# GpSimd preparation of the two-part expert tokens in `attend`: staging through a scratch buffer with a combined copy count

A Trainium2 kernel in raw Bass, reviewed for correctness before it was run.

## The reference

~~~python
import numpy as np
import jax
import jax.numpy as jnp
def _softmax(x, axis=-1):
    return jax.nn.softmax(x, axis=axis)
def _gelu(x):
    return jax.nn.gelu(x, approximate=True)
def _silu(x):
    return jax.nn.silu(x)
def _sigmoid(x):
    return jax.nn.sigmoid(x)
def _layernorm(x, axis=-1, eps=1e-05):
    m = jnp.mean(x, axis=axis, keepdims=True)
    v = jnp.var(x, axis=axis, keepdims=True)
    return (x - m) / jnp.sqrt(v + eps)
def _scatter_add(tgt, idx, src, axis=0):
    return tgt.at[idx].add(src)
def _segment_sum(src, seg, n):
    return jax.ops.segment_sum(src, seg, n)
kernel_name = 'mk_seq_preln_d1_jaxref_r4_4c3b13'
def setup_inputs(seed: int=0):
    np.random.seed(seed)
    _w = jnp.asarray
    def _L0_attn_setup():
        import jax, jax.numpy as jnp
        import numpy as np
        B, L, D = (8, 1024, 256)
        EPS = 1e-05
        key = jax.random.key(seed)
        ks = jax.random.split(key, 8)
        s = 0.02
        return {'x': jax.random.normal(ks[0], (B, L, D), dtype=jnp.float32), 'decay': jnp.full((D,), 0.9, dtype=jnp.float32), 'Wr': jax.random.normal(ks[1], (D, D), dtype=jnp.float32) * s, 'br': jnp.zeros((D,), dtype=jnp.float32), 'Wg': jax.random.normal(ks[2], (D, D), dtype=jnp.float32) * s, 'bg': jnp.zeros((D,), dtype=jnp.float32), 'Wo': jax.random.normal(ks[3], (D, D), dtype=jnp.float32) * s, 'bo': jnp.zeros((D,), dtype=jnp.float32), 'ln_w': jnp.ones((D,), dtype=jnp.float32), 'ln_b': jnp.zeros((D,), dtype=jnp.float32)}
    _L0_attn_in = _L0_attn_setup()
    def _L0_ffn_setup():
        import jax, jax.numpy as jnp
        import numpy as np
        NUM_HEADS = 16
        TOP_K = 2
        key = jax.random.key(seed)
        ks = jax.random.split(key, 5)
        B, S, D, E = (4, 512, 256, 8)
        scale = 0.02
        return {'x': jax.random.normal(ks[0], (B, S, D), dtype=jnp.float32), 'W_qkv': jax.random.normal(ks[1], (D, 3 * D), dtype=jnp.float32) * scale, 'b_qkv': jnp.zeros((3 * D,), dtype=jnp.float32), 'W_gate': jax.random.normal(ks[2], (D, E), dtype=jnp.float32) * scale, 'b_gate': jnp.zeros((E,), dtype=jnp.float32), 'W_experts': jax.random.normal(ks[3], (E, D, D), dtype=jnp.float32) * scale, 'b_experts': jnp.zeros((E, D), dtype=jnp.float32)}
    _L0_ffn_in = _L0_ffn_setup()
    _d = {'L0_attn_x': _L0_attn_in['x'], 'L0_attn_decay': _L0_attn_in['decay'], 'L0_attn_Wr': _L0_attn_in['Wr'], 'L0_attn_br': _L0_attn_in['br'], 'L0_attn_Wg': _L0_attn_in['Wg'], 'L0_attn_bg': _L0_attn_in['bg'], 'L0_attn_Wo': _L0_attn_in['Wo'], 'L0_attn_bo': _L0_attn_in['bo'], 'L0_attn_ln_w': _L0_attn_in['ln_w'], 'L0_attn_ln_b': _L0_attn_in['ln_b'], 'L0_ffn_W_qkv': _L0_ffn_in['W_qkv'], 'L0_ffn_b_qkv': _L0_ffn_in['b_qkv'], 'L0_ffn_W_gate': _L0_ffn_in['W_gate'], 'L0_ffn_b_gate': _L0_ffn_in['b_gate'], 'L0_ffn_W_experts': _L0_ffn_in['W_experts'], 'L0_ffn_b_experts': _L0_ffn_in['b_experts']}
    _x0 = _d['L0_attn_x']
    _d['L0_attn_x'] = jax.random.normal(jax.random.fold_in(jax.random.key(seed), 1), (4, 2048, 256), dtype=_x0.dtype)
    del _x0
    return _d
def reference(L0_attn_x, L0_attn_decay, L0_attn_Wr, L0_attn_br, L0_attn_Wg, L0_attn_bg, L0_attn_Wo, L0_attn_bo, L0_attn_ln_w, L0_attn_ln_b, L0_ffn_W_qkv, L0_ffn_b_qkv, L0_ffn_W_gate, L0_ffn_b_gate, L0_ffn_W_experts, L0_ffn_b_experts):
    def _L0_attn_ref(x, decay, Wr, br, Wg, bg, Wo, bo, ln_w, ln_b):
        import jax, jax.numpy as jnp
        import numpy as np
        B, L, D = (8, 1024, 256)
        EPS = 1e-05
        b, l, d = x.shape
        decay_factor = jax.nn.sigmoid(decay)
        one_minus = 1.0 - decay_factor
        z = jax.nn.sigmoid(jnp.einsum('bld,ed->ble', x, Wg) + bg)
        x_t_first = jnp.moveaxis(x, 1, 0)
        z_t_first = jnp.moveaxis(z, 1, 0)
        def step(h, inp):
            x_t, z_t = inp
            pred_x = h @ Wr.T + br
            error = x_t - pred_x
            h_new = decay_factor * h + one_minus * (z_t * error)
            return (h_new, h_new)
        h0 = jnp.zeros((b, d), dtype=x.dtype)
        _, ys = jax.lax.scan(step, h0, (x_t_first, z_t_first))
        y = jnp.moveaxis(ys, 0, 1)
        mean = jnp.mean(y, axis=-1, keepdims=True)
        var = jnp.mean(jnp.square(y - mean), axis=-1, keepdims=True)
        y = (y - mean) * jax.lax.rsqrt(var + EPS) * ln_w + ln_b
        return jnp.einsum('bld,ed->ble', y, Wo) + bo
    def _L0_ffn_ref(x, W_qkv, b_qkv, W_gate, b_gate, W_experts, b_experts):
        import jax, jax.numpy as jnp
        import numpy as np
        NUM_HEADS = 16
        TOP_K = 2
        B, S, D = x.shape
        H = NUM_HEADS
        hd = D // H
        E = W_gate.shape[-1]
        qkv = (x @ W_qkv + b_qkv).reshape(B, S, 3, H, hd)
        q, k, v = (qkv[:, :, 0], qkv[:, :, 1], qkv[:, :, 2])
        attn = jnp.einsum('bqhd,bkhd->bhqk', q, k) / jnp.sqrt(jnp.asarray(hd, x.dtype))
        attn = jax.nn.softmax(attn, axis=-1)
        attn_out = jnp.einsum('bhqk,bkhd->bqhd', attn, v).reshape(B, S, D)
        gate = jax.nn.softmax(x @ W_gate + b_gate, axis=-1)
        top_g, top_i = jax.lax.top_k(gate, TOP_K)
        combine = jnp.sum(jax.nn.one_hot(top_i, E, dtype=x.dtype) * top_g[..., None], axis=2)
        expert_out = jnp.einsum('bsd,edf->bsef', x, W_experts) + b_experts
        moe_out = jnp.einsum('bsef,bse->bsf', expert_out, combine)
        return attn_out + moe_out
    x = L0_attn_x
    x = x + _L0_attn_ref(_layernorm(x, axis=-1), L0_attn_decay, L0_attn_Wr, L0_attn_br, L0_attn_Wg, L0_attn_bg, L0_attn_Wo, L0_attn_bo, L0_attn_ln_w, L0_attn_ln_b)
    x = x + _L0_ffn_ref(_layernorm(x, axis=-1), L0_ffn_W_qkv, L0_ffn_b_qkv, L0_ffn_W_gate, L0_ffn_b_gate, L0_ffn_W_experts, L0_ffn_b_experts)
    return x
_drawn_inputs = setup_inputs
def setup_inputs(seed=0):
    import zlib
    import numpy as np
    out = dict(_drawn_inputs(seed))
    spreads = {'L0_attn_decay': (0.8999999761581421, 0.2),
     'L0_attn_br': (0.0, 0.1),
     'L0_attn_bg': (0.0, 0.447),
     'L0_attn_bo': (0.0, 0.1),
     'L0_attn_ln_w': (1.0, 0.2),
     'L0_attn_ln_b': (0.0, 0.1),
     'L0_ffn_b_qkv': (0.0, 0.1),
     'L0_ffn_b_gate': (0.0, 0.1),
     'L0_ffn_b_experts': (0.0, 0.349)}
    factors = {}
    for name, (base, spread) in spreads.items():
        noise = np.random.default_rng([zlib.crc32(name.encode()), seed]).standard_normal(out[name].shape)
        drawn = base * np.exp(spread * noise) if base else spread * noise
        out[name] = jnp.asarray(drawn.astype(out[name].dtype))
    for name, factor in factors.items():
        out[name] = (out[name] * factor).astype(out[name].dtype)
    return out
~~~

## The kernel before

This version passed the check below.

Parts that the change does not touch are left out, as marked.

~~~python
from contextlib import ExitStack, nullcontext
import concourse.bass as bass
from concourse import mybir
F32 = mybir.dt.float32
F32R = mybir.dt.float32r
BF16 = mybir.dt.bfloat16
I32 = mybir.dt.int32
ALU = mybir.AluOpType
ACT = mybir.ActivationFunctionType
AX = mybir.AxisListType
P = 128
B, L, D = 4, 2048, 256
DH = D // P
T = B * L
TILES = T // P
EPS = 1e-5
SPAN = 512
SPANS = T // SPAN
STEPS = 32
CHUNKS = L // STEPS
LANES = B * CHUNKS
GL = LANES // 2
GB = B // 2
SWEEPS = 4
TOLERANCE = 2.0 ** -21
HEADS, HD = 16, 16
E, TOP_K = 8, 2
V_DECAY, V_BR, V_BG, V_LNW, V_LNB, V_BQ, V_BK = range(0, 14, 2)
NVEC = 14
# ... lines 30 to 38 left out
def statistics(nc, vec, own, s, sums, spread, n):
# ... lines 40 to 42 left out
    own.add(nc.vector.tensor_tensor(s["a"][:, 0:n], me, mo, ALU.add))
    own.add(nc.vector.tensor_tensor(s["b"][:, 0:n], me, mo, ALU.subtract))
    own.add(nc.vector.tensor_tensor(s["c"][:, 0:n], qe, qo, ALU.add))
    own.wait(vec)
# ... lines 47 to 71 left out
def normalise_and_gate(nc, k):
    X, gain, drive, vec_in = k["xy"], k["gain"], k["drive"], k["vec"]
    with ExitStack() as ctx:
        sem = lambda name: ctx.enter_context(nc.semaphore(name))
        sb = lambda name, shape, dt=F32: ctx.enter_context(nc.sbuf_tensor(name, shape, dt))
        ps = lambda name, shape, dt=F32: ctx.enter_context(nc.psum_tensor(name, shape, dt))
        PARTS = 8
        PT = TILES // PARTS
# ... lines 80 to 101 left out
        def _(vec):
# ... lines 103 to 113 left out
            def normalised(g, u):
                for j in range(4):
                    ins = nc.vector.tensor_scalar(xn[:, u, j, :], X[:, bass.ds(g * 4 + j, 1), :].rearrange("p o d -> p (o d)"),
                                                  s["mean"][:, bass.ds(g * 4 + j, 1)],
                                                  s["rstd"][:, bass.ds(g * 4 + j, 1)], ALU.subtract, ALU.mult)
                ins.then_inc(xn_ready, 1)
            def second_half(g, u):
                vec.wait_ge(xnT_psum, g + 1)
                nc.vector.tensor_copy(drive[:, 1, bass.ds(g * SPAN, SPAN)], xnT_ps[:, u, 1, :]).then_inc(xnT_ready, 1)
            def gain_and_drive(mine, g):
# ... lines 124 to 128 left out
                for m in range(DH):
                    mine.add(nc.vector.scalar_tensor_tensor(
                        out=drive[:, m, bass.ds(g * SPAN, SPAN)], in0=drive[:, m, bass.ds(g * SPAN, SPAN)],
                        scalar=vec_in[:, V_BR + m:V_BR + m + 1], in1=gain[:, m, bass.ds(g * SPAN, SPAN)],
                        op0=ALU.subtract, op1=ALU.mult))
            def body(g, u, is_first, is_last, ends):
                if not is_last:
# ... lines 136 to 193 left out
def sweep(nc, k, name, count, when=always, first=0):
# ... lines 195 to 197 left out
    gain = k["gain"][:].rearrange("p m (c s) -> p m c s", s=STEPS)
    at_step = lambda a, g, t: a[:, :, g * GL:(g + 1) * GL, bass.ds(t + first, 1)].rearrange("p m c o -> p m (c o)")
    S = STEPS - first
    with ExitStack() as ctx:
        sem = lambda n: ctx.enter_context(nc.semaphore(f"{name}_{n}"))
        sb = lambda n, shape, dt=F32: ctx.enter_context(nc.sbuf_tensor(f"{name}_{n}", shape, dt))
        ps = lambda n, shape, dt=F32: ctx.enter_context(nc.psum_tensor(f"{name}_{n}", shape, dt))
# ... lines 205 to 215 left out
        TURN = 2
        @block.vector
        def _(vec):
            with when(vec), vec.Fori(0, count) as n:
# ... lines 220 to 227 left out
                with vec.Fori(0, S) as t:
                    turn = Steps(own, n * (4 + TURN * S) + 4 + t * TURN)
                    for g in range(2):
# ... lines 231 to 236 left out
                        nc.vector.tensor_tensor(state[:, g, :, :], free[:, g, :, :], bent[:, g, :, :],
                                                ALU.subtract).then_inc(state_ready[g], 1)
                for g in range(2):
                    vec.wait_ge(state_ready[g], (n + 1) * (S + 1))
# ... lines 241 to 253 left out
        def _(act):
# ... lines 255 to 260 left out
            with when(act), act.Fori(0, count) as n:
# ... lines 262 to 264 left out
                with act.Fori(0, S) as t:
                    for g in range(2):
                        act.wait_ge(state_ready[g], n * (S + 1) + t + 2)
                        keep_state(g)
                        nc.scalar.copy(at_step(hist, g, t), state[:, g, :, :]).then_inc(stored[g], 1)
        @block.gpsimd
        def _(pool):
            with when(pool), pool.Fori(0, count) as n:
                with pool.Fori(0, S) as t:
                    for g in range(2):
                        for m in range(DH):
                            pool.wait_ge(kept_ready[g], (n * (S + 1) + t) * DH + m + 1)
                            ins = nc.gpsimd.tensor_tensor(free[:, g, m, :], kept[:, g, m, :], at_step(drive, g, t)[:, m, :], ALU.add)
                        ins.then_inc(free_ready[g], 1)
def prepare_sweeps(nc, k):
    with ExitStack() as ctx:
        wr_in = ctx.enter_context(nc.semaphore("wr_in"))
# ... lines 282 to 291 left out
def look_at_defect(nc, k):
    with ExitStack() as ctx:
        sem = lambda n: ctx.enter_context(nc.semaphore(f"defect_{n}"))
        sb = lambda n, shape, dt=F32: ctx.enter_context(nc.sbuf_tensor(f"defect_{n}", shape, dt))
        size, gap, wide = sb("size", [P, 2, DH, GL]), sb("gap", [P, 2, DH, GL]), sb("wide", [P, 2, DH, GL])
        most, bound, close, all_close = sb("most", [P, DH]), sb("bound", [P, DH]), sb("close", [P, 2, DH, GL]), sb("all_close", [P, 1])
        total = ctx.enter_context(nc.psum_tensor("defect_total", [P, 1], F32))
# ... lines 299 to 301 left out
        def _(vec):
# ... lines 303 to 308 left out
            for g in range(2):
                for m in range(DH):
                    mine.add(nc.vector.tensor_tensor(lanes_of(gap, g)[:, m, :, 1:CHUNKS],
                                                     lanes_of(k["state"], g)[:, m, :, 0:CHUNKS - 1],
                                                     lanes_of(k["start"], g)[:, m, :, 1:CHUNKS], ALU.subtract))
            mine.add(nc.vector.tensor_reduce(most[:], size[:].rearrange("p g m c -> p m g c"), AX.XY, ALU.max))
            mine.wait(vec)
# ... lines 316 to 329 left out
def project_states(nc, k):
    hist = k["xy"][:].rearrange("p t d -> p (t d)").rearrange("p (m t) -> p m t", m=DH)
    vec_in = k["vec"]
    SLOTS = 4
    with ExitStack() as ctx:
        sem = lambda n: ctx.enter_context(nc.semaphore(f"proj_{n}"))
        sb = lambda n, shape, dt=F32: ctx.enter_context(nc.sbuf_tensor(f"proj_{n}", shape, dt))
        ps = lambda n, shape, dt=F32: ctx.enter_context(nc.psum_tensor(f"proj_{n}", shape, dt))
# ... lines 338 to 361 left out
        def _(sp):
# ... lines 363 to 378 left out
            for u in range(SLOTS):
                sp.wait_ge(x1_out[u], 16 * SPANS // SLOTS)
        @block.gpsimd
        def _(pool):
            pool.wait_ge(added_ready, 1)
            with pool.Fori(0, SPANS // SLOTS) as i:
                for u in range(SLOTS):
                    pool.wait_ge(x_in[u], i * 16 + 16)
                    nc.gpsimd.tensor_tensor(x1[:, u, :, :], x1[:, u, :, :], added[:].unsqueeze(1).to_broadcast([P, 4, D]),
                                            ALU.add).then_inc(xb_ready, 1)
        @block.scalar
# ... lines 390 to 432 left out
        def _(vec):
# ... lines 434 to 452 left out
            for q in range(DH):
                nc.vector.tensor_tensor(centred[:, q, :], scaled[:, q, :], o_ps[:, 0, 0, :], ALU.subtract)
            nc.vector.tensor_tensor(added[:], o_ps[:, 1, 0, :], bo[:], ALU.add).then_inc(added_ready, 1)
            vec.wait_ge(root_ready, 1)
# ... lines 457 to 478 left out
def run_block(nc, sems, build_block):
    with nc.Block() as block:
        build_block(block)
    for s in sems:
        nc.gpsimd.sem_clear(s)
    nc.all_engine_barrier()
SAFE = 160.0
Q_PARTS = (0, 0, 1, 0, 2, 1)
K_PARTS = (3, 4, 3, 5, 3, 4)
ROWS = 6 * 16
GH = 4
# ... lines 490 to 497 left out
def shift_by_bound(nc, k, s, m):
    return nc.gpsimd.tensor_tensor(k["qst"][ROWS:ROWS + 3, s, :, :], k["kst"][ROWS:ROWS + 3, s, :, :],
                                   k["shift"][ROWS:ROWS + 3, bass.ds(m * 8 + s * GH, GH)].unsqueeze(2).to_broadcast([3, GH, L]),
                                   ALU.mult)
def project_queries_and_keys(nc, k, b):
    acc, parts, xnT, vec_in = k["acc"], k["parts"], k["xnT"], k["vec"]
    NT, G = L // P, L // SPAN
    with ExitStack() as ctx:
        names = []
        def sem(n):
            names.append(ctx.enter_context(nc.semaphore(f"qk_{n}")))
            return names[-1]
        sb = lambda n, shape, dt=F32: ctx.enter_context(nc.sbuf_tensor(f"qk_{n}", shape, dt))
        ps = lambda n, shape, dt=F32: ctx.enter_context(nc.psum_tensor(f"qk_{n}", shape, dt))
        wqk = sb("wqk", [P, DH, 2 * D])
        free = k["qst"][:].rearrange("p s h t -> p (s h t)").bitcast(F32).rearrange("p (n t) -> p n t", t=SPAN)
        whole = free[:, 0:4, :]
        size = free[:, 4:8, :]
        rest = free[:, 8:12, :]
# ... lines 517 to 521 left out
        q_ps = ps("q_ps", [P, 4, SPAN])
        w_in, x_first, x_rest, own = sem("w_in"), sem("x_first"), sem("x_rest"), sem("own")
        xn_ready, xT_psum, low_ready, high_ready = sem("xn_ready"), sem("xT_psum"), sem("low_ready"), sem("high_ready")
        q_psum, whole_ready, size_ready, rest_ready, second_ready, third_ready = (
# ... lines 526 to 528 left out
        def blocks(block):
            x1v = k["x1"].rearrange("(b j p) d -> p b j d", p=P, j=NT)
            @block.sync
            def _(sp):
                for arrived, lo, hi in ((x_first, 0, 4), (x_rest, 4, NT)):
                    sp.dma_start(acc[:, lo:hi, :], x1v[:, bass.ds(b, 1), lo:hi, :].rearrange("p b j d -> p (b j) d")).then_inc(arrived, 16)
                sp.dma_start(wqk[:], k["in_wqkv"].rearrange("(k p) e -> p k e", p=P)[:, :, 0:2 * D]).then_inc(w_in, 16)
            @block.scalar
            def _(act):
# ... lines 538 to 541 left out
                for g in range(G):
                    at = slice(g * SPAN, (g + 1) * SPAN)
                    for o in range(4):
# ... lines 545 to 547 left out
                        if g:
                            act.wait_ge(rest_ready, n - 3)
                            act.wait_ge(peaks_ready, g)
                        nc.scalar.activation(whole[:, o, :], q_ps[:, o, :], ACT.Identity, bias=vec_in[:, v:v + 1])
                        nc.scalar.activation(parts[:, 3 * (o // 2), o % 2, at], q_ps[:, o, :],
                                             ACT.Identity, bias=vec_in[:, v:v + 1]).then_inc(whole_ready, 1)
                        nc.scalar.activation(size[:, o, :], q_ps[:, o, :], ACT.Abs, bias=vec_in[:, v:v + 1]).then_inc(size_ready, 1)
                        if o == 1 and g + 1 < G:
                            low_half(g + 1)
            @block.gpsimd
            def _(pool):
                for n in range(4 * G):
                    g, o = n // 4, n % 4
                    at, first = slice(g * SPAN, (g + 1) * SPAN), 3 * (o // 2)
                    pool.wait_ge(second_ready, n + 1)
                    nc.gpsimd.tensor_tensor(parts[:, first + 2, o % 2, at], rest[:, o, :],
                                            parts[:, first + 1, o % 2, at], ALU.subtract).then_inc(third_ready, 1)
            @block.tensor
            def _(pe):
# ... lines 567 to 594 left out
            def _(vec):
                mine = Steps(own)
                def normalise(g):
                    if g:
                        vec.wait_ge(xT_psum, g)
                    for j in range(4):
                        t = b * NT + (g * 4 + j)
                        ins = nc.vector.tensor_scalar(xn[:, j, :], acc[:, g * 4 + j, :], k["mean1"][:, bass.ds(t, 1)],
                                                      k["rstd1"][:, bass.ds(t, 1)], ALU.subtract, ALU.mult)
                    ins.then_inc(xn_ready, 1)
                def high_half(g):
                    vec.wait_ge(xT_psum, g + 1)
                    nc.vector.tensor_copy(xnT[:, 1, g * SPAN:(g + 1) * SPAN], xT_ps[:, g % 2, 1, :]).then_inc(high_ready, 1)
                    if g + 1 < G:
                        normalise(g + 1)
                vec.wait_ge(x_first, 16)
                normalise(0)
                vec.wait_ge(x_rest, 16)
                high_half(0)
                for g in range(G):
                    at = slice(g * SPAN, (g + 1) * SPAN)
                    for o in range(4):
                        n, first = 4 * g + o, 3 * (o // 2)
                        vec.wait_ge(whole_ready, n + 1)
                        if g:
                            vec.wait_ge(third_ready, n - 3)
                        nc.vector.tensor_tensor(rest[:, o, :], whole[:, o, :], parts[:, first, o % 2, at],
                                                ALU.subtract).then_inc(rest_ready, 1)
                        vec.wait_ge(rest_ready, n + 1)
                        nc.vector.tensor_copy(parts[:, first + 1, o % 2, at], rest[:, o, :]).then_inc(second_ready, 1)
                        if o == 1 and g + 1 < G:
                            high_half(g + 1)
# ... lines 627 to 644 left out
def route_and_project_values(nc, k):
    acc, values, xnT, share = k["acc"], k["values"], k["xnT"], k["share"]
    NT, G = L // P, L // SPAN
    with ExitStack() as ctx:
        names = []
        def sem(n):
            names.append(ctx.enter_context(nc.semaphore(f"v_{n}")))
            return names[-1]
        sb = lambda n, shape, dt=F32: ctx.enter_context(nc.sbuf_tensor(f"v_{n}", shape, dt))
        ps = lambda n, shape, dt=F32: ctx.enter_context(nc.psum_tensor(f"v_{n}", shape, dt))
# ... lines 655 to 663 left out
        def blocks(block):
            @block.sync
            def _(sp):
# ... lines 667 to 669 left out
                sp.wait_ge(arrived, load_stacks(nc, k, sp, 0, 0, arrived))
            @block.gpsimd
            def _(pool):
                shift_by_bound(nc, k, 0, 0)
            @block.scalar
# ... lines 675 to 681 left out
                    for q in range(DH):
                        ins = nc.tensor.matmul(l_ps[:, t, :], xnT[:, q, at], k["wgate"][:, q, :], start=(q == 0), stop=(q == DH - 1))
                ins.then_inc(l_psum, 1)
                pe.wait_ge(w_in, 48)
                for n in range(NT // 2):
                    if n >= 2:
                        pe.wait_ge(v_taken, n - 1)
                    for j in range(2):
                        t = 2 * n + j
                        for q in range(DH):
                            ins = nc.tensor.matmul(v_ps[:, n % 2, j, :], xnT[:, q, t * P:(t + 1) * P], wv[:, q, :],
                                                   start=(q == 0), stop=(q == DH - 1))
                    ins.then_inc(v_psum, 1)
                pe.wait_ge(shareT_ready, 1)
                for g in range(G):
                    if g >= 2:
                        pe.wait_ge(b_taken, g - 1)
                    for j in range(4):
                        for r in range(4):
                            at = slice(32 * r, 32 * r + 32)
                            ins = nc.tensor.matmul(b_ps[at, g % 2, j, :], shareT[at, 4 * g + j, :], bexp[at, :], start=True, stop=True)
                    ins.then_inc(b_psum, 1)
            @block.vector
            def _(vec):
                mine = Steps(own)
                def take_values(n):
                    vec.wait_ge(v_psum, n + 1)
                    nc.vector.tensor_tensor(values[:, 2 * n:2 * n + 2, :, 0:HD],
                                            v_ps[:, n % 2, :, :].rearrange("p j (h d) -> p j h d", d=HD),
                                            bv[:].rearrange("p (h d) -> p h d", d=HD).unsqueeze(1).to_broadcast([P, 2, HEADS, HD]),
                                            ALU.add).then_inc(v_taken, 1)
                def then(ins):
                    mine.add(ins)
                    mine.wait(vec)
                spread = lambda a: a[:].unsqueeze(2).to_broadcast([P, NT, E])
                vec.wait_ge(l_psum, 1)
                then(nc.vector.tensor_tensor(pr[:], l_ps[:], k["bgate"][:].unsqueeze(1).to_broadcast([P, NT, E]), ALU.add))
                then(nc.vector.tensor_reduce(top[:], pr[:], AX.X, ALU.max))
                nc.vector.tensor_tensor(lg[:], pr[:], spread(top), ALU.subtract).then_inc(lg_ready, 1)
                vec.wait_ge(w_in, 48)
                take_values(0)
                take_values(1)
                vec.wait_ge(ex_ready, 1)
                then(nc.vector.tensor_reduce(tot[:], ex[:], AX.X, ALU.add))
                then(nc.vector.reciprocal(inv[:], tot[:]))
                then(nc.vector.tensor_tensor(pr[:], ex[:], spread(inv), ALU.mult))
                take_values(2)
                take_values(3)
                full = [P, NT, E, E]
                each, other = pr[:].unsqueeze(3).to_broadcast(full), pr[:].unsqueeze(2).to_broadcast(full)
                mine.add(nc.vector.tensor_tensor(more[:], other, each, ALU.is_gt))
                then(nc.vector.tensor_tensor(same[:], other, each, ALU.is_equal))
                then(nc.vector.tensor_tensor(same[:], same[:], k["lower"][:].unsqueeze(1).to_broadcast(full), ALU.mult))
                take_values(4)
                take_values(5)
                then(nc.vector.tensor_tensor(more[:], more[:], same[:], ALU.add))
                then(nc.vector.tensor_reduce(rank[:], more[:], AX.X, ALU.add))
                then(nc.vector.scalar_tensor_tensor(out=share[:, :, 0:E], in0=rank[:], scalar=TOP_K - 0.5, in1=pr[:],
                                                    op0=ALU.is_lt, op1=ALU.mult))
                nc.vector.transpose(shareT[:].rearrange("p t c -> p (t c)"), share[:].rearrange("p t c -> p (t c)")).then_inc(shareT_ready, 1)
                take_values(6)
                take_values(7)
                for g in range(G):
                    vec.wait_ge(b_psum, g + 1)
                    nc.vector.tensor_tensor(acc[:, 4 * g:4 * g + 4, :], b_ps[:, g % 2, :, :], acc[:, 4 * g:4 * g + 4, :],
                                            ALU.add).then_inc(b_taken, 1)
        run_block(nc, names, blocks)
class Maxima:
    QT = L // P
    def __init__(self, nc, k, s, sem, s_ps, n_ps, room):
        self.nc, self.k, self.s, self.s_ps, self.n_ps = nc, k, s, s_ps, n_ps
        n = GH * self.QT
        self.big, self.neg = room[:, 0:n], room[:, n:2 * n]
        self.rows, self.left = room[0:n, SPAN:SPAN + P], room[0:n, SPAN + P:SPAN + 2 * P]
        self.three = room[0:n, 2 * SPAN:2 * SPAN + 3 * P // 2].bitcast(BF16).rearrange("n (i t) -> n i t", i=3)
        self.m_psum, self.m_taken, self.neg_ready, self.n_psum, self.m_own, self.three_ready, self.moved = (
            sem(x) for x in ("m_psum", "m_taken", "neg_ready", "n_psum", "m_own", "three_ready", "moved"))
    def tensor(self, pe):
        nc, k, s = self.nc, self.k, self.s
        flat = lambda a: a[0:ROWS, s, :, :].rearrange("r h t -> r (h t)")
        pe.sem_inc(self.m_taken, 1)
        with pe.Fori(0, GH * self.QT) as n:
            pe.wait_ge(self.m_taken, n + 1)
            for c in range(4):
                ins = nc.tensor.matmul(self.s_ps[:, c // 2, c % 2, :], flat(k["qst"])[:, bass.ds(n * P, P)],
                                       flat(k["kst"])[:, bass.ds((n // self.QT) * L + c * SPAN, SPAN)], start=True, stop=True)
            ins.then_inc(self.m_psum, 1)
        pe.wait_ge(self.neg_ready, 1)
        nc.tensor.transpose(self.n_ps, self.neg, k["ident"][:]).then_inc(self.n_psum, 1)
        pe.wait_ge(self.moved, 48)
    def vector(self, vec):
        nc = self.nc
        with vec.Fori(0, GH * self.QT) as n:
            vec.wait_ge(self.m_psum, n + 1)
            nc.vector.tensor_reduce(self.big[:, bass.ds(n, 1)], self.s_ps[:, 0:2, :, :], AX.XYZ, ALU.max).then_inc(self.m_taken, 1)
        vec.wait_ge(self.m_taken, GH * self.QT + 1)
        nc.vector.tensor_scalar(self.neg, self.big, -1.0, None, ALU.mult).then_inc(self.neg_ready, 1)
        mine = Steps(self.m_own)
        rows, left, three = self.rows, self.left, self.three
        vec.wait_ge(self.n_psum, 1)
        mine.add(nc.vector.tensor_copy(rows, self.n_ps))
        mine.wait(vec)
        mine.add(nc.vector.tensor_copy(three[:, 0, :], rows))
        mine.wait(vec)
        mine.add(nc.vector.tensor_tensor(left, rows, three[:, 0, :], ALU.subtract))
        mine.wait(vec)
        mine.add(nc.vector.tensor_copy(three[:, 1, :], left))
        mine.wait(vec)
        nc.vector.tensor_tensor(three[:, 2, :], left, three[:, 1, :], ALU.subtract).then_inc(self.three_ready, 1)
    def sync(self, sp):
        sp.wait_ge(self.three_ready, 1)
        for i in range(3):
            sp.dma_start(self.k["qst"][ROWS + i:ROWS + i + 1, self.s, :, :].rearrange("o h (t c) -> o (h t) c", c=P),
                         self.three[:, i, :]).then_inc(self.moved, 16)
        sp.wait_ge(self.moved, 48)
PIECES = tuple((x_part, w_part, q) for x_part, w_part in ((0, 0), (0, 1), (1, 0)) for q in range(DH))
PIECES_AFTER = (0, 0, 2, 2, 2, 2, 2, 2, 2, 2, 2, 1, 1, 1, 1, 2)
PIECES_AFTER_IN_LAST = (0, 0, 2, 2, 2, 2, 2, 2, 2, 2, 2, 2, 2, 2, 0, 0)
TURN_AFTER = 1
def attend(nc, k, s, hp):
    qst, kst, acc, share = k["qst"], k["kst"], k["acc"], k["share"]
    KT, UNITS, QS = L // P, 2 * (L // P), L // SPAN
    VC = HD + 1
    when = unless(k["ranged"])
    with ExitStack() as ctx:
        names = []
        def sem(n):
            names.append(ctx.enter_context(nc.semaphore(f"att{s}_{n}")))
            return names[-1]
        sb = lambda n, shape, dt=F32: ctx.enter_context(nc.sbuf_tensor(f"att{s}_{n}", shape, dt))
        ps = lambda n, shape, dt=F32: ctx.enter_context(nc.psum_tensor(f"att{s}_{n}", shape, dt))
        probs = sb("probs", [P, 4, 2, SPAN])
        mixed = sb("mixed", [P, SPAN])
        vg = sb("vg", [P, KT, GH, VC])
        xt = sb("xt", [P, 2, 2, DH, P], F32R)
        wp = sb("wp", [P, 2, DH, 2 * D], F32R)
        inv, out = sb("inv", [P, 4 * GH]), sb("out", [P, 4 * GH, HD])
        s_ps = ps("s_ps", [P, 3, 2, SPAN])
        pv_ps, x_ps = ps("pv_ps", [P, SPAN]), ps("x_ps", [P, SPAN])
        s_psum, exp_done, pv_done, mixed_ready, turned, own, vg_ready, xt_ready, e_psum, x_taken, arrived, shifted = (
            sem(n) for n in ("s_psum", "exp_done", "pv_done", "mixed_ready", "turned", "own", "vg_ready", "xt_ready",
                             "e_psum", "x_taken", "arrived", "shifted"))
        maxima = Maxima(nc, k, s, sem, s_ps, x_ps[0:GH * (L // P), 0:P], probs[:].rearrange("p u h t -> p (u h t)"))
        NT = SPAN // P
        TAKEN = NT + 1
        t_pair = 2 * (hp * 2 + s)
        w_ready, x_first = sem("w_ready"), sem("x_first")
        def query_spans(eng, body):
            body(0, True, False)
            with eng.Fori(1, QS - 1) as it:
                body(it, False, False)
            body(QS - 1, False, True)
        def blocks(block):
            @block.sync
            def _(sp):
                with when(sp):
                    maxima.sync(sp)
                stacks = load_stacks(nc, k, sp, 1 - s, hp if s == 0 else 1 - hp, arrived)
                sp.wait_ge(w_ready, 2)
                load_experts(k, sp, hp * 2 + 1 if s == 0 else 2 - hp * 2).then_inc(arrived, 16)
                sp.wait_ge(arrived, stacks + 16)
            @block.gpsimd
            def _(pool):
                def tiles(it, is_first):
                    for n in range(NT):
                        t = it * NT + n
                        if n >= 2 or not is_first:
                            pool.wait_ge(e_psum, t - 1)
                        tokens = k["xnT"][:, :, bass.ds(t * P, P)]
                        nc.gpsimd.tensor_copy(xt[:, n % 2, 0, :, :], tokens).then_inc(x_first, 1)
                        pool.wait_ge(x_first, t + 1)
                        nc.gpsimd.tensor_tensor(xt[:, n % 2, 1, :, :], tokens, xt[:, n % 2, 0, :, :].bitcast(F32),
                                                ALU.subtract).then_inc(xt_ready, 1)
                tiles(0, True)
                pool.wait_ge(xt_ready, NT)
                shift_by_bound(nc, k, 1 - s, hp if s == 0 else 1 - hp).then_inc(shifted, 1)
                pool.wait_ge(shifted, 1)
                with pool.Fori(1, QS) as it:
                    tiles(it, False)
            @block.tensor
            def _(pe):
                with when(pe):
                    maxima.tensor(pe)
                def scores(it, u, is_first=False):
                    if u >= 3:
                        pe.wait_ge(exp_done, it * UNITS + u - 2)
                    elif not is_first:
                        pe.wait_ge(exp_done, it * UNITS - UNITS + (31, 32, 30)[u])
                    kt, pair = u // 2, u % 2
                    for h in range(2):
                        ins = nc.tensor.matmul(s_ps[:, u % 3, h, :], kst[0:ROWS + 3, s, 2 * pair + h, kt * P:(kt + 1) * P],
                                               qst[0:ROWS + 3, s, 2 * pair + h, bass.ds(it * SPAN, SPAN)], start=True, stop=True)
                    ins.then_inc(s_psum, 1)
                def scores_ahead(it, u, is_last):
                    if u < UNITS:
                        scores(it, u)
                    elif not is_last:
                        scores(it + 1, u - UNITS)
                def turn_back(it):
                    pe.wait_ge(mixed_ready, it)
                    pe.wait_ge(x_taken, it * TAKEN - 1)
                    for c in range(4):
                        ins = nc.tensor.transpose(x_ps[:, c * P:(c + 1) * P], mixed[:, c * P:(c + 1) * P], k["ident"][:])
                    ins.then_inc(turned, 1)
                def experts(it, piece, is_first):
                    n, i = piece // len(PIECES), piece % len(PIECES)
                    if i == 0:
                        pe.wait_ge(xt_ready, it * NT + n + 1)
                        if n == 0 and is_first:
                            pe.wait_ge(w_ready, 2)
                        if n or not is_first:
                            pe.wait_ge(x_taken, it * TAKEN + n)
                    x_part, w_part, q = PIECES[i]
                    ins = nc.tensor.matmul(x_ps[:], xt[:, n % 2, x_part, q, :], wp[:, w_part, q, :],
                                           start=(i == 0), stop=(i == len(PIECES) - 1))
                    if i == len(PIECES) - 1:
                        ins.then_inc(e_psum, 1)
                def body(it, is_first, is_last):
                    if is_first:
                        for u in range(3):
                            scores(it, u, True)
                    for kt in range(KT):
                        scores_ahead(it, 2 * kt + 3, is_last)
                        pe.wait_ge(exp_done, it * UNITS + 2 * kt + 2)
                        if kt == 0:
                            if is_first:
                                pe.wait_ge(vg_ready, 1)
                            else:
                                pe.wait_ge(mixed_ready, it)
                        for h in range(GH):
                            ins = nc.tensor.matmul(pv_ps[32 * h:32 * h + VC, :], vg[:, kt, h, :],
                                                   probs[:, (2 * kt + h // 2) % 4, h % 2, :], start=(kt == 0), stop=(kt == KT - 1))
                        ins.then_inc(pv_done, 1)
                        if kt < KT - 1:
                            scores_ahead(it, 2 * kt + 4, is_last)
                        if kt == TURN_AFTER and not is_first:
                            turn_back(it)
                        pieces = PIECES_AFTER_IN_LAST if is_last else PIECES_AFTER
                        for piece in range(sum(pieces[:kt]), sum(pieces[:kt + 1])):
                            experts(it, piece, is_first)
                    scores_ahead(it, 2 * KT + 2, is_last)
                nc.tensor.matmul(pv_ps[:], k["zero"][0:ROWS, :], kst[0:ROWS, s, 0, 0:SPAN], start=True, stop=True)
                query_spans(pe, body)
                turn_back(QS)
            @block.scalar
            def _(act):
                nc.scalar.copy(wp[:, 0, :, :], k["wpair"][:]).then_inc(w_ready, 1)
                def body(it, is_first, is_last):
                    for u in range(UNITS):
                        act.wait_ge(s_psum, it * UNITS + u + 1)
                        if u >= 4 or not is_first:
                            act.wait_ge(pv_done, it * KT + u // 2 - 1)
                        nc.scalar.activation(probs[:, u % 4, :, :], s_ps[:, u % 3, :, :], ACT.Exp,
                                             scale=HD ** -0.5).then_inc(exp_done, 1)
                query_spans(act, body)
            @block.vector
            def _(vec):
                nc.vector.tensor_copy(vg[:], k["values"][:, :, bass.ds(hp * 8 + s * 4, 4), :]).then_inc(vg_ready, 1)
                vec.wait_ge(w_ready, 1)
                nc.vector.tensor_tensor(wp[:, 1, :, :], k["wpair"][:], wp[:, 0, :, :].bitcast(F32), ALU.subtract).then_inc(w_ready, 1)
                with when(vec):
                    maxima.vector(vec)
                def empty_products(it):
                    vec.wait_ge(pv_done, it * KT + KT)
                    nc.vector.tensor_copy(mixed[:], pv_ps[:]).then_inc(mixed_ready, 1)
                def take_turned(mine, it):
                    vec.wait_ge(turned, it)
                    heads = x_ps[:].rearrange("p (g e) -> p g e", e=32)
                    mine.add(nc.vector.reciprocal(inv[:], heads[:, :, HD]))
                    mine.wait(vec)
                    nc.vector.tensor_tensor(out[:], heads[:, :, 0:HD], inv[:].unsqueeze(2).to_broadcast([P, 4 * GH, HD]),
                                            ALU.mult).then_inc(x_taken, 1)
                    vec.wait_ge(x_taken, it * TAKEN)
                    at = acc[:, bass.ds(it * 4 - 4, 4), bass.ds(hp * P + s * 64, GH * HD)]
                    mine.add(nc.vector.tensor_tensor(at, at, out[:].rearrange("p (c h) d -> p c (h d)", c=4), ALU.add))
                    mine.wait(vec)
                def body(it, is_first, is_last):
                    mine = Steps(own, 0 if is_first else it * (NT + 2) - 2)
                    if not is_first:
                        take_turned(mine, it)
                    for n in range(NT):
                        t = it * NT + n
                        at = acc[:, bass.ds(t, 1), :].rearrange("p o d -> p (o d)")
                        if n == NT - 1 and not is_last:
                            empty_products(it)
                        vec.wait_ge(e_psum, t + 1)
                        for e in range(2):
                            ins = nc.vector.scalar_tensor_tensor(
                                out=at, in0=x_ps[:, e * D:(e + 1) * D],
                                scalar=share[:, bass.ds(t, 1), bass.ds(t_pair + e, 1)].rearrange("p o c -> p (o c)"),
                                in1=at, op0=ALU.mult, op1=ALU.add)
                            if e == 0:
                                mine.add(ins)
                                mine.wait(vec)
                        ins.then_inc(x_taken, 1)
                        vec.wait_ge(x_taken, it * TAKEN + n + 1)
                    if is_last:
                        empty_products(it)
                query_spans(vec, body)
                take_turned(Steps(own, QS * (NT + 2) - 2), QS)
        run_block(nc, names, blocks)
def store_batch(nc, k, b):
    with ExitStack() as ctx:
        stored = ctx.enter_context(nc.semaphore("batch_stored"))
        def blocks(block):
            @block.sync
            def _(sp):
                sp.dma_start(k["out"].rearrange("(b j p) d -> p b j d", p=P, j=L // P)[:, bass.ds(b, 1), :, :]
# ... lines 990 to 994 left out
def load_ffn_constants(nc, k):
    with ExitStack() as ctx:
        arrived = ctx.enter_context(nc.semaphore("ffn_arrived"))
# ... lines 998 to 1015 left out
def feed_forward(nc, k):
    with ExitStack() as ctx:
        sb = lambda n, shape, dt=F32: ctx.enter_context(nc.sbuf_tensor(n, shape, dt))
# ... lines 1019 to 1038 left out
def build(nc, io):
    with ExitStack() as ctx:
        sb = lambda name, shape, dt=F32: ctx.enter_context(nc.sbuf_tensor(name, shape, dt))
# ... lines 1042 to 1047 left out
        with ExitStack() as scan:
            sb2 = lambda name, shape, dt=F32: scan.enter_context(nc.sbuf_tensor(name, shape, dt))
            k["xy"] = sb2("xy", [P, TILES, D])
            inner = scan.enter_context(ExitStack())
            sb2 = lambda name, shape, dt=F32: inner.enter_context(nc.sbuf_tensor(name, shape, dt))
# ... lines 1053 to 1067 left out
def kernel(L0_attn_x, L0_attn_decay, L0_attn_Wr, L0_attn_br, L0_attn_Wg, L0_attn_bg, L0_attn_Wo, L0_attn_bo,
# ... lines 1069 to 1101 left out
    io = {n: nc.dram_tensor(n, a.shape, mybir.dt.from_np(a.dtype), kind="ExternalInput").ap() for n, a in arrays.items()}
    io["out"] = nc.dram_tensor("out", (T, D), F32, kind="ExternalOutput").ap()
    io["x1"] = nc.dram_tensor("x1", (T, D), F32).ap()
# ... lines 1105 to 1108 left out
~~~

## The change

For each token tile the GpSimd engine splits the normalised tokens into a rounded float32r part and the float32r remainder, which the expert matmuls use as a two-part operand. The new version copies the tokens from `xnT` into a scratch tile `whole` and into the first part back to back, and counts both copies on one semaphore, `copied`. One wait then covers both copies. The subtraction takes its operands from the scratch tile and the rounded part instead of reading the dynamic slice of `xnT` again.

~~~diff
--- before.py
+++ after.py
@@ -813,8 +813,9 @@
         probs = sb("probs", [P, 4, 2, SPAN])
         mixed = sb("mixed", [P, SPAN])
         vg = sb("vg", [P, KT, GH, VC])
         xt = sb("xt", [P, 2, 2, DH, P], F32R)
+        whole = sb("whole", [P, DH, P])
         wp = sb("wp", [P, 2, DH, 2 * D], F32R)
         inv, out = sb("inv", [P, 4 * GH]), sb("out", [P, 4 * GH, HD])
         s_ps = ps("s_ps", [P, 3, 2, SPAN])
         pv_ps, x_ps = ps("pv_ps", [P, SPAN]), ps("x_ps", [P, SPAN])
@@ -824,9 +825,9 @@
         maxima = Maxima(nc, k, s, sem, s_ps, x_ps[0:GH * (L // P), 0:P], probs[:].rearrange("p u h t -> p (u h t)"))
         NT = SPAN // P
         TAKEN = NT + 1
         t_pair = 2 * (hp * 2 + s)
-        w_ready, x_first = sem("w_ready"), sem("x_first")
+        w_ready, copied = sem("w_ready"), sem("copied")
         def query_spans(eng, body):
             body(0, True, False)
             with eng.Fori(1, QS - 1) as it:
                 body(it, False, False)
@@ -846,13 +847,14 @@
                     for n in range(NT):
                         t = it * NT + n
                         if n >= 2 or not is_first:
                             pool.wait_ge(e_psum, t - 1)
+                        first, second = xt[:, n % 2, 0, :, :], xt[:, n % 2, 1, :, :]
                         tokens = k["xnT"][:, :, bass.ds(t * P, P)]
-                        nc.gpsimd.tensor_copy(xt[:, n % 2, 0, :, :], tokens).then_inc(x_first, 1)
-                        pool.wait_ge(x_first, t + 1)
-                        nc.gpsimd.tensor_tensor(xt[:, n % 2, 1, :, :], tokens, xt[:, n % 2, 0, :, :].bitcast(F32),
-                                                ALU.subtract).then_inc(xt_ready, 1)
+                        nc.gpsimd.tensor_copy(whole[:], tokens).then_inc(copied, 1)
+                        nc.gpsimd.tensor_copy(first, tokens).then_inc(copied, 1)
+                        pool.wait_ge(copied, 2 * t + 2)
+                        nc.gpsimd.tensor_tensor(second, whole[:], first.bitcast(F32), ALU.subtract).then_inc(xt_ready, 1)
                 tiles(0, True)
                 pool.wait_ge(xt_ready, NT)
                 shift_by_bound(nc, k, 1 - s, hp if s == 0 else 1 - hp).then_inc(shifted, 1)
                 pool.wait_ge(shifted, 1)
~~~

## The check

The check is the build for the chip, then a run in the instruction-level simulator with its race detector on. The run must end, and the outputs must be finite and agree with the reference within bounds. The ways it can end:

A. it passes
B. a data race: two accesses to the same memory (SBUF, PSUM or DRAM) that nothing orders, a PSUM bank conflict among them
C. a semaphore race: a wait that different increments can meet, or an increment or clear that is not ordered with a wait and can change what the wait sees
D. deadlock or hang: instructions wait on each other for ever, whether the build finds the cycle, the simulator stops, or the run times out
E. NaN or inf turns up in an output or on the way
F. wrong values: finite, but they differ from the reference by more than the check allows
G. a read of memory that was never written or still holds another tile's data, or an access out of bounds
H. the build refuses the kernel: no space, an operand or instruction that the hardware rules do not allow, or a check of the builder such as low-precision accumulation
I. the chip stops the program with an error

## The review, before the run

**Counts on `copied`.** Each tile adds two, and tile `t` waits with `pool.wait_ge(copied, 2 * t + 2)`. Tile 0 waits for 2, tile 3 for 8, and tile 4 (the first in the `Fori`) for 10. The last tile, 15, waits for 32. Only Pool increments the semaphore, and the next two increments issue after the wait. No other increment can meet it, and `sem("copied")` puts it in `names`, so `run_block` clears it. Safe.

**Read after write.** The subtraction reads `whole` and `first`. Both copies are complete at 2t+2, so both reads are ordered.

**`xt` slots.** Tile t rewrites slot `n % 2` after `pool.wait_ge(e_psum, t - 1)`. That means PE has finished tile t-2 in the same slot. PE had itself waited `xt_ready` for t-1, so the subtraction of tile t-2 has also completed. Unchanged and safe. `xt_ready` still rises by one per tile, so PE's `it * NT + n + 1` and Pool's `wait_ge(xt_ready, NT)` hold.

**`whole`, the doubtful place.** It is `sb("whole", [P, DH, P])`, a single buffer, while `xt` has two slots.
- Pool's first copy writes it in every tile, and Pool's subtraction reads it in every tile.
- Tile 0: the copies bring `copied` to 2, the wait passes, and the subtraction of tile 0 starts reading `whole`. Its completion goes only to `xt_ready`.
- Tile 1: with `n = 1` and `is_first`, the guard `if n >= 2 or not is_first` is false, so there is no wait at all. The next instruction is `nc.gpsimd.tensor_copy(whole[:], tokens)`, which overwrites what the subtraction of tile 0 reads.
- Tile 2 waits `e_psum >= 1`, which covers tile 0 only. The subtraction of tile 1 may still be in flight. In general tile t waits for t-1 finished tiles, while the subtraction at risk is that of tile t-1, which needs `xt_ready >= t`.
- The `copied` wait orders the subtraction after the copies of its own tile, but says nothing about the subtraction's own end. `xt_ready` is awaited on Pool only once, before `shift_by_bound`, so only the step from tile 3 to tile 4 is covered.

This write after read therefore rests on Pool program order alone. The GPSIMD page of the Trainium skill says that an instruction's completion gates only what waits on its semaphore, and that a core starts the next instruction once its own share is done. Each core serves the same 16 partitions in both instructions, so silicon would probably keep the values right. A detector that wants a semaphore edge between overlapping accesses would report it. The visible code elsewhere never leaves such reuse open: the old `xt` reuse was closed through `e_psum`, and `inv` and `out` are closed by explicit waits. The old code subtracted straight from `xnT`, so this hazard is new. Two slots would close it through the existing `e_psum` wait, and so would `pool.wait_ge(xt_ready, t)` before the copy.

**Space.** `whole` takes 1 KiB per partition. The large tensors whose shapes can be read or inferred (`qst`, `kst`, `parts`, `xnT`, `acc`, `values`, `share`, `wpair`) come to about 167 KiB. The locals of `attend` add about 35.3 KiB, and constants perhaps 2 KiB. That gives roughly 205 KiB against the 208 KiB usable in the SBUF page of the Trainium skill. It is tight but probably fits.

**Shapes and dtypes.** `whole` is float32 `[P, 2, 128]`, the shape of `tokens`. `first` and `second` are float32r slices of the same shape, and `first.bitcast(F32)` is as before. Every element of `whole` is written before it is read.

**Numerics.** The copy is exact, so the remainder equals the old one if the order holds.

**Deadlock.** Pool's new wait depends only on Pool's own earlier copies.

Least trust: the reuse of `whole` from one tile to the next.

A 0.32, B 0.56, C 0.02, D 0.01, E 0.01, F 0.02, G 0.01, H 0.04, I 0.01

Forecast: B

## The result

The version failed with a data race.

~~~text
RaceCondition: Single-core race (core 0)
WRITE(att0_whole) without proper synchronization with prior op READ(att0_whole) which is Pool instruction #680, but this WRITE is only synchronized with Pool instructions through #679.
Prior Instruction I-3090 :  PL TensorTensor wait:S[att0_copied]>=2 out=[dt.float32r@att0_xt_set+256:[[1024, 128], [1, 256]]] in=[dt.float32@att0_whole_set:[[256, 128], [1, 256]], dt.float32@att0_xt_set:[[1024, 128], [1, 256]]] op=AluOpType.subtract  update:S[att0_xt_ready]++1
Current Instruction I-3091 :  PL TensorCopy out=[dt.float32@att0_whole_set:[[256, 128], [1, 256]]] in=[dt.float32@xnT_set+128:[[4096, 128], [2048, 2], [1, 128]]]  update:S[att0_copied]++1
~~~

## The repair

A later version passed the same check. Against the failing version:

~~~diff
--- before.py
+++ after.py
@@ -842,18 +842,20 @@
                 load_experts(k, sp, hp * 2 + 1 if s == 0 else 2 - hp * 2).then_inc(arrived, 16)
                 sp.wait_ge(arrived, stacks + 16)
             @block.gpsimd
             def _(pool):
                 def tiles(it, is_first):
                     for n in range(NT):
                         t = it * NT + n
                         if n >= 2 or not is_first:
                             pool.wait_ge(e_psum, t - 1)
+                        if n or not is_first:
+                            pool.wait_ge(xt_ready, t)
                         first, second = xt[:, n % 2, 0, :, :], xt[:, n % 2, 1, :, :]
                         tokens = k["xnT"][:, :, bass.ds(t * P, P)]
                         nc.gpsimd.tensor_copy(whole[:], tokens).then_inc(copied, 1)
                         nc.gpsimd.tensor_copy(first, tokens).then_inc(copied, 1)
                         pool.wait_ge(copied, 2 * t + 2)
                         nc.gpsimd.tensor_tensor(second, whole[:], first.bitcast(F32), ALU.subtract).then_inc(xt_ready, 1)
                 tiles(0, True)
                 pool.wait_ge(xt_ready, NT)
                 shift_by_bound(nc, k, 1 - s, hp if s == 0 else 1 - hp).then_inc(shifted, 1)
~~~

## Why

**The lines.** The change adds one scratch buffer, `whole = sb("whole", [P, DH, P])`, with no slot index. Every tile writes it with `nc.gpsimd.tensor_copy(whole[:], tokens).then_inc(copied, 1)`. Every tile then reads it with `nc.gpsimd.tensor_tensor(second, whole[:], first.bitcast(F32), ALU.subtract).then_inc(xt_ready, 1)`. Except at tile 4, nothing makes the next tile's write wait for that read.

**How the message arises.** The prior instruction waits for `S[att0_copied]>=2`. `2 * t + 2` equals 2 only at t = 0, so it is the subtraction of tile 0. Its output `att0_xt_set+256` agrees: slot 0, second part, after 256 elements of the first part. The current instruction reads `xnT_set+128`, and `t * P` is 128 at t = 1, so it is the first copy of tile 1.

1. Tile 0 issues its two copies, and `copied` reaches 2.
2. `pool.wait_ge(copied, 2 * t + 2)` passes. Pool is now ordered after both copies, which fits "only synchronized with Pool instructions through #679".
3. The subtraction, #680, is issued. Its completion goes only to `xt_ready`.
4. Tile 1 has `n = 1` and `is_first`, so `if n >= 2 or not is_first` is false and no wait is issued.
5. The copy into `whole` is issued while #680 may still be reading it. Program order on Pool does not count as ordering for the detector, so it reports the write against the read.

The `e_psum` wait would not help later tiles either. At tile t it asks for t - 1 finished tiles, so the newest subtraction it covers is that of tile t - 2. The last reader of `whole` is tile t - 1. The exception is tile 4, before which `pool.wait_ge(xt_ready, NT)` stands. The output shows one report, so the later tiles are read from the code.

**Why the earlier version was ordered.** Its subtraction read `xnT`, which these lines never write, and `xt`. `xt` has two slots, and a slot is rewritten two tiles later. The wait `e_psum >= t - 1` means PE has finished tile t - 2, after PE itself waited for `xt_ready >= t - 1`. The new buffer has a reuse distance of one tile, and that wait is one tile too weak for it.

**The repair.** Two lines do it: `if n or not is_first:` and `pool.wait_ge(xt_ready, t)`. Only Pool's subtractions raise `xt_ready`, by one per tile, so value t means that tiles 0 to t - 1 have finished subtracting. Tile 1 waits for 1, tile 2 for 2 and tile 15 for 15. At each wait exactly t increments have been issued, so no other increment can meet it. The guard leaves out tile 0, which has no earlier reader in this block.

This cures the missing order, because the wait names the completion of the very instruction that reads the buffer. At tile 4 it repeats what `wait_ge(xt_ready, NT)` already gave. The `copied` counts, the two copies and the subtraction are unchanged, and no other line changes.

**Other ways.** Two slots, `whole[:, n % 2, :, :]`, would rest on the existing `e_psum` wait (not run).

**Not settled.** The failing run does not show what values it would have produced. The repaired version passed with `whole` at the same size, so space was not a problem.

## On a chip

Harm on a chip looks unlikely, but no chip run is shown. The GPSIMD page of the Trainium skill says that each core starts the next instruction after finishing its own share of the last, and documents stale reads only across cores; here each core reads and rewrites the same 16 partitions of `whole`. What remains is an order that rests on engine behaviour and on no semaphore.

## The review in hindsight

The review was right, and the step that decided it was the comparison under "`whole`, the doubtful place". It set the reuse distance of the new buffer, one tile, against the wait in front of the write: "tile t waits for t-1 finished tiles, while the subtraction at risk is that of tile t-1, which needs `xt_ready >= t`". It also picked the pair that the tool reported, the subtraction of tile 0 and the first copy of tile 1, by working out that the guard is false at `n = 1` in the first span.

The wait it proposed, `pool.wait_ge(xt_ready, t)`, is the one the repair adds. The 0.32 left on A came from the question whether the detector accepts program order within one Pool queue. The run answers that it does not. No flaw in the argument shows.

## What to carry to other kernels

When a change adds a scratch buffer to a pipelined loop, count its slots and find the last reader of the slot being rewritten. A wait that protects a two-slot neighbour can be one trip too weak for a one-slot buffer. A wait on the producers' semaphore orders the read after the writes, but says nothing about the end of the read; the next write needs a wait or an explicit drain that implies the reader's completion, for instance a wait on the semaphore that the reader raises. The race detector asked for this even though writer and reader stood on the same engine queue.
